# A change to a kernel

A Trainium2 kernel in raw Bass. Each change is traced through the code before it is run; then its result is given, and at the end why.

## The inputs

From the reference program:

~~~python
kernel_name = 'mk_adaln_d1_jaxref_r4_f8030c'
_drawn_inputs = setup_inputs
def setup_inputs(seed: int=0):
    np.random.seed(seed)
    _w = jnp.asarray
    def _L0_attn_setup():
        import jax, jax.numpy as jnp
        import numpy as np
        BATCH, SEQ, D_MODEL, D_STATE = (4, 1024, 512, 256)
        key = jax.random.key(seed)
        kx, kb, kc = jax.random.split(key, 3)
        x = jax.random.normal(kx, (BATCH, SEQ, D_MODEL), dtype=jnp.float32)
        B = jax.random.normal(kb, (D_STATE, D_MODEL), dtype=jnp.float32) * 0.01
        C = jax.random.normal(kc, (D_MODEL, D_STATE), dtype=jnp.float32) * 0.01
        D = jnp.zeros((D_MODEL,), dtype=jnp.float32)
        return {'x': x, 'B': B, 'C': C, 'D': D}
    _L0_attn_in = _L0_attn_setup()
    def _L0_ffn_setup():
        import jax, jax.numpy as jnp
        import numpy as np
        E = 8
        K = 2
        DIM = 512
        INTER = 352
        N_SHARED = 2
        STD = 0.02
        key = jax.random.key(seed)
        ks = jax.random.split(key, 9)
        B, S = (2, 512)
        return {'x': jax.random.normal(ks[0], (B, S, DIM), dtype=jnp.float32), 'gate_w': jax.random.normal(ks[1], (E, DIM), dtype=jnp.float32) * STD, 'router_bias': jnp.zeros((E,), dtype=jnp.float32), 'W1': jax.random.normal(ks[2], (E, DIM, INTER), dtype=jnp.float32) * STD, 'W3': jax.random.normal(ks[3], (E, DIM, INTER), dtype=jnp.float32) * STD, 'W2': jax.random.normal(ks[4], (E, INTER, DIM), dtype=jnp.float32) * STD, 'sw1': jax.random.normal(ks[5], (N_SHARED * INTER, DIM), dtype=jnp.float32) * STD, 'sw3': jax.random.normal(ks[6], (N_SHARED * INTER, DIM), dtype=jnp.float32) * STD, 'sw2': jax.random.normal(ks[7], (DIM, N_SHARED * INTER), dtype=jnp.float32) * STD}
    _L0_ffn_in = _L0_ffn_setup()
    _L0_c = _w((lambda *s: np.random.randn(*s).astype(np.float32) * 0.05)(1, 512))
    _L0_wmod = _w((lambda *s: np.random.randn(*s).astype(np.float32) * 0.05)(512, 6 * 512) * 512 ** (-0.5))
    _d = {'L0_attn_x': _L0_attn_in['x'], 'L0_attn_B': _L0_attn_in['B'], 'L0_attn_C': _L0_attn_in['C'], 'L0_attn_D': _L0_attn_in['D'], 'L0_ffn_gate_w': _L0_ffn_in['gate_w'], 'L0_ffn_router_bias': _L0_ffn_in['router_bias'], 'L0_ffn_W1': _L0_ffn_in['W1'], 'L0_ffn_W3': _L0_ffn_in['W3'], 'L0_ffn_W2': _L0_ffn_in['W2'], 'L0_ffn_sw1': _L0_ffn_in['sw1'], 'L0_ffn_sw3': _L0_ffn_in['sw3'], 'L0_ffn_sw2': _L0_ffn_in['sw2'], 'L0_c': _L0_c, 'L0_wmod': _L0_wmod}
    _x0 = _d['L0_attn_x']
    _d['L0_attn_x'] = jax.random.normal(jax.random.fold_in(jax.random.key(seed), 1), (1, 2048, 512), dtype=_x0.dtype)
    del _x0
    return _d
def setup_inputs(seed=0):
    import zlib
    import numpy as np
    out = dict(_drawn_inputs(seed))
    spreads = {'L0_attn_D': (0.0, 0.325), 'L0_ffn_router_bias': (0.0, 0.8)}
    factors = {'L0_attn_B': 6.532,
     'L0_attn_C': 6.521,
     'L0_ffn_gate_w': 8.0,
     'L0_ffn_W1': 7.96,
     'L0_ffn_W3': 7.806,
     'L0_ffn_W2': 7.794,
     'L0_ffn_sw1': 3.999,
     'L0_ffn_sw3': 3.911,
     'L0_ffn_sw2': 3.904}
    for name, (base, spread) in spreads.items():
        noise = np.random.default_rng([zlib.crc32(name.encode()), seed]).standard_normal(out[name].shape)
        drawn = base * np.exp(spread * noise) if base else spread * noise
        out[name] = jnp.asarray(drawn.astype(out[name].dtype))
    for name, factor in factors.items():
        out[name] = (out[name] * factor).astype(out[name].dtype)
    return out
~~~

## The kernel

This version passes the check below. Parts that the changes do not touch are left out, as marked.

~~~python
from contextlib import ExitStack
import concourse.bass as bass
from concourse import mybir
F32 = mybir.dt.float32
F32R = mybir.dt.float32r
BF16 = mybir.dt.bfloat16
I32 = mybir.dt.int32
U32 = mybir.dt.uint32
ALU = mybir.AluOpType
ACT = mybir.ActivationFunctionType
AX = mybir.AxisListType
P = 128
T, D, N, F, E = 2048, 512, 256, 352, 8
KD, KN = D // P, N // P
NT = T // P
NP = NT // 2
# ... lines 17 to 30 left out
CB = 2
NB = 2 * CB
# ... lines 33 to 50 left out
def build(nc, x, ccol, wmod, bt, ct, dvec, gwt, rb, w_all, consts, out):
    hs = nc.dram_tensor("hs_rows", (T, D), F32, kind="Internal").ap()
    xs = nc.dram_tensor("xs_rows", (E * R + P, D), F32, kind="Internal").ap()
    ys = nc.dram_tensor("ys_rows", (SMAX * P, D), F32, kind="Internal").ap()
    with ExitStack() as ctx:
        def sb(name, shape, dt=F32):
            return ctx.enter_context(nc.sbuf_tensor(name, shape, dt))
        def sem(name):
            return ctx.enter_context(nc.semaphore(name))
# ... lines 60 to 117 left out
        idxb = sb("idxb", [P, 2 * NB], U32)
# ... lines 119 to 147 left out
        hrow = [mods[:, 0:2, :], tmpa[:, :, :]]
        rowb = [raw[:, 2 * t * D:2 * t * D + 2 * D].rearrange("p (k d) -> p k d", k=2) for t in range(NB)]
# ... lines 150 to 172 left out
        s_bhi, s_blo = sem("s_bhi"), sem("s_blo")
        s_chi = sem("s_chi")
        s_sign, s_abs = sem("s_sign"), sem("s_abs")
        s_xu = sem("s_xu")
        s_fold = sem("s_fold")
        s_foldc = sem("s_foldc")
        s_a12 = sem("s_a12")
        chain = sem("chain")
        pchain = sem("pchain")
        s_bn1, s_st1, s_rs1, s_ve1 = sem("s_bn1"), sem("s_st1"), sem("s_rs1"), sem("s_ve1")
        s_mone, s_neg1, s_nm1 = sem("s_mone"), sem("s_neg1"), sem("s_nm1")
        s_bn2, s_st2, s_rs2, s_ve2 = sem("s_bn2"), sem("s_st2"), sem("s_rs2"), sem("s_ve2")
        s_t = sem("s_t")
        s_tT = sem("s_tT")
        s_thi = sem("s_thi")
        s_tlo = sem("s_tlo")
        s_stp = sem("s_stp")
        s_tanh = sem("s_tanh")
        s_shi = sem("s_shi")
        s_slo = sem("s_slo")
        s_xa, s_xb, s_xd = sem("s_xa"), sem("s_xb"), sem("s_xd")
        s_at = sem("s_at")
        s_x1 = sem("s_x1")
        s_u = sem("s_u")
        s_h2 = sem("s_h2")
        s_nat = sem("s_nat")
        s_h2T = sem("s_h2T")
        s_lg = sem("s_lg")
        s_gwh, s_gwl = sem("s_gwh"), sem("s_gwl")
        s_sc = sem("s_sc")
        s_rt = sem("s_rt")
        s_hrow = [sem("s_hrow"), sem("s_hrow_last")]
        s_w2g = sem("s_w2g")
        s_scat = sem("s_scat")
        s_rank = sem("s_rank")
        s_row, s_tab = sem("s_row"), sem("s_tab")
        s_pad = sem("s_pad")
        w_hi, w_raw, w_ready = [sem(f"w_hi{k}") for k in range(NW)], sem("w_raw"), sem("w_ready")
        q = {}
        for sec in "ASC":
            for n in ("xt", "xhi", "xlo", "up", "silu", "g", "gt", "ghi", "glo", "dn", "y", "idx"):
                q[sec, n] = sem(f"{n}_{sec}")
            q[sec, "xin"] = [sem(f"xin{j}_{sec}") for j in range(2)]
            q[sec, "ydma"] = [sem(f"ydma{j}_{sec}") for j in range(2)]
        s_gath = [sem(f"s_gath{j}") for j in range(2)]
        s_c2, s_c3, s_c4 = sem("s_c2"), sem("s_c3"), sem("s_c4")
        s_by, s_bx, s_bidx = sem("s_by"), sem("s_bx"), sem("s_bidx")
        s_brow = [sem(f"s_brow{t}") for t in range(NB)]
        s_b1, s_b2, s_b3, s_b4, s_bout = (sem(n) for n in ("s_b1", "s_b2", "s_b3", "s_b4", "s_bout"))
        block = ctx.enter_context(nc.Block())
        WM = [1, 0, 2, 4, 3, 5]
        SLOT, LOADED, MBANK = [0, 1, 2, 0, 1, 0], [16, 16, 16, 32, 32, 48], [0, 1, 0, 1, 7, 7]
        def iterations(eng, body, first=0):
            for it in range(first, 5):
                body(it, it, it)
            with eng.Fori(5, NP) as it:
                body(it, 5, NP - 1)
            for it in range(NP, NP + 3):
                body(it, it, it)
        at = [0]
        def value(eng, v):
            if isinstance(v, int):
                return v
            at[0] += 1
            reg = eng.alloc_register(f"value{at[0]}")
            eng.reg_mov(reg, v)
            return reg
# ... lines 240 to 251 left out
        def routes(lo, hi):
            return lo - 4 >= 0 and hi - 4 < NP
        def steps(eng, step, known, unrolled=False):
            for i in range(CB):
                for j in range(2):
                    step(i, j, None, "B")
# ... lines 258 to 276 left out
        def _(sp):
# ... lines 278 to 285 left out
            sp.dma_start(c_in[:, :], ccol).then_inc(l_small, 16)
            sp.dma_start(cst[:, :], consts).then_inc(l_small, 16)
            piece(0)
            sp.dma_start(x_all[:, 0:2, :], x_v[0][:, 0:2, :]).then_inc(l_x[0], 16)
            piece(1)
            sp.dma_start(x_all[:, 2:4, :], x_v[0][:, 2:4, :]).then_inc(l_x23, 16)
            sp.dma_start(btr, bt).then_inc(l_bt, 16)
            piece(2)
            sp.dma_start(cga[:, :, :], ct).then_inc(l_attn, 16)
            sp.dma_start(dbc, dvec.to_broadcast([P, D])).then_inc(l_attn, 16)
            piece(3)
            def shared(k):
                a, b = PIECES[k]
                sp.dma_start(raw[:, a:b], w_all[SHARED_A * P:(SHARED_A + 1) * P, a:b]).then_inc(l_w0[k], 16)
            shared(0)
            shared(1)
            piece(4)
            sp.wait_ge(s_mod, 3)
            tiles(1)
            piece(5)
            shared(2)
            sp.dma_start(gw[:, :, :], gwt).then_inc(l_gate, 16)
            sp.dma_start(rbias[:, :], rb.to_broadcast([P, E])).then_inc(l_gate, 16)
            sp.wait_ge(pchain, 3)
            sp.dma_start(ys[SMIN * P:, :].rearrange("(s p) d -> p s d", p=P),
                         zrow[:, :].unsqueeze(1).to_broadcast([P, SMAX - SMIN, D])).then_inc(s_pad, 16)
            sp.dma_start(xs[E * R:, :], zrow[:, :]).then_inc(s_pad, 16)
            sp.dma_start(xs[0:E * R, :].rearrange("(e r) d -> r e d", r=R)[0:P],
                         zrow[:, :].unsqueeze(1).to_broadcast([P, E, D])).then_inc(s_pad, 16)
            sp.wait_ge(s_mod, 6)
            for g in range(2, 4):
# ... lines 317 to 322 stand in the diff
                    sp.wait_ge(s_h2T, NP)
# ... lines 324 to 339 stand in the diff
                    sp.dma_start(hs[bass.ds(p * 2 * P, 2 * P), :].rearrange("(b p) d -> p b d", p=P),
                                 h2[:, :, :]).then_inc(s_nat, 16)
            sp.wait_ge(s_a12, 3)
            sp.wait_ge(s_colT, 1)
            iterations(sp, body)
            def next_b(s, j):
                row = row_of(s * 2 + (j + 3))
                sp.wait_ge(q["S", "xt"], s * 2 + (j + 2 + NB))
                load(xs, 1 - j, row)
            def next_c(s, j, tile):
                sp.wait_ge(q["S", "xt"], s * 2 + (j + 2 + NB))
                load(hs, 1 - j, tile * P)
            def row_of(n):
                return sp.value_load(ti[0:1, bass.ds(n + TB_ROW, 1)], min_val=0, max_val=E * R)
            def store_y(s, j):
                sp.wait_ge(q["S", "y"], s * 2 + (j + 1))
                sp.dma_start(ys[bass.ds(s * (2 * P) + j * P, P), :], ybuf[:, j, :]).then_inc(q["S", "ydma"][j], 16)
            def store_out(c, j):
                sp.wait_ge(s_c4, (c - CB) * 2 + (j + 1))
                sp.dma_start(out[bass.ds(c * (2 * P) + j * P, P), :], ybuf[:, j, :]).then_inc(q["C", "ydma"][j], 16)
            def store_first(t):
                sp.wait_ge(s_b4, t + 1)
                sp.dma_start(out[t * P:(t + 1) * P, :], rowb[t][:, 1, :]).then_inc(s_bout, 16)
            for t in range(2, NB):
                sp.wait_ge(q["S", "xt"], t - 1)
                load(hs, t % 2, t * P)
            sp.wait_ge(s_pad, 48)
            sp.wait_ge(s_scat, 64 * NP)
            sp.wait_ge(s_row, 1)
            for n in range(3):
                row = row_of(n)
                sp.wait_ge(q["S", "xt"], NB - 1 + n)
                load(xs, n % 2, row)
            sp.wait_ge(s_tab, 1)
            iters = pairs_of_b(sp)
            next_b(0, 0)
            next_b(0, 1)
            store_y(0, 0)
            with sp.Fori(1, iters - 2) as s:
                for j in range(2):
                    next_b(s, j)
                    store_y(s - 1 + j, 1 - j)
            next_b(iters - 2, 0)
            store_y(iters - 3, 1)
            for n in range(-3, 0):
                j = n % 2
                next_c(iters + (n - j) // 2, j, NB + n + 3)
                store_y(iters + (n - j) // 2 - 1 + j, 1 - j)
            for c in range(CB, NP):
                for j in range(2):
                    if 2 * c + j + 3 < NT:
                        next_c(iters + (c - CB), j, 2 * c + j + 3)
                    if c + j == CB:
                        store_y(iters - 1, 1)
                    elif 2 * c + j + 3 < NT:
                        store_out(c - 1 + j, 1 - j)
                    m = (c - CB) * 2 + j - 4
                    if 0 <= m < 2 * NB and m % 2 == 1:
                        store_first(m // 2)
            for c in (NP - 2, NP - 1):
                for j in range(2):
                    store_out(c, j)
            for j in range(2):
                sp.wait_ge(q["C", "ydma"][j], 16 * (NP - CB))
            sp.wait_ge(s_bout, 16 * NB)
        @block.gpsimd
        def _(pool):
# ... lines 407 to 411 left out
            def fetch_raw(row):
                pool.dma_start(raw[:, :], w_all[bass.ds(row * P, P), :]).then_inc(w_raw, 16)
            def fetch(row, off, pieces=range(NW)):
                for k in pieces:
                    a, b = PIECES[k]
                    pool.dma_start(whi[:, bass.ds(off + (SH + a), b - a)], w_all[bass.ds(row * P, P), a:b],
# ... lines 418 to 431 left out
            def low(n, off, pieces=range(NW)):
                raw_there, hi_there = value(pool, n * 16), value(pool, n * 16)
                for k in pieces:
# ... lines 435 to 439 left out
                    pool.tensor_tensor(wlo[:, bass.ds(off + (SH + a), b - a)], raw[:, a:b],
                                       whi[:, bass.ds(off + (SH + a), b - a)].bitcast(F32),
# ... lines 442 to 447 left out
            def with_d(p):
# ... lines 449 to 452 left out
                xp = x_all[:, bass.ds(p * 2, 2), :]
# ... lines 454 to 468 left out
            def body(it, lo, hi):
                if lo == 2:
                    times_d(1)
                    first_root(it, lo)
                if live(2, lo, hi):
                    p = it - 2
                    pool.wait_ge(s_st2, p * 2 + 2)
                    pool.tensor_tensor(ve2[:, :], mv2[:, :, 1], eps_t[:, :], ALU.add).then_inc(s_ve2, 1)
                    pool.wait_ge(s_ve2, p + 1)
                    if lo > 2:
                        pool.wait_ge(s_h2, p * 2)
                    pool.tensor_tensor(rs2[:, :], ve2[:, :], mhalf[:, :], ALU.pow).then_inc(s_rs2, 1)
                if live(0, lo, hi) and lo != 2:
                    first_root(it, lo)
                if lo == 2:
                    with_d(1)
                if lo > 2 and live(0, lo, hi):
                    times_d(it)
                    with_d(it)
                if lo == hi == 3:
                    pool.wait_ge(w_ready, NW)
                    fetch_raw(SHARED_B)
                    fetch(SHARED_B, WSZ)
                if lo in (NP, NP + 1):
                    pool.wait_ge(s_h2, (lo - 2) * 2 + 2)
                    low(1, WSZ, [[0, 1], [2]][lo - NP])
                if lo == NP + 2:
                    pool.wait_ge(w_ready, 2 * NW)
                    for t in range(2):
                        pool.wait_ge(q["S", "xin"][t], 16)
# ... lines 499 to 504 stand in the diff
                    for j in range(2):
                        for k in range(2):
                            pool.indirect_dma_start(
                                xs[:, :], bass.IndirectOffsetOnAxis(ap=idx4[last][:, 2 * j + k:2 * j + k + 1], axis=0),
                                hrow[last][:, j, :], None).then_inc(s_scat, 16)
                if lo == NP + 2:
# ... lines 511 to 519 stand in the diff
            pool.wait_ge(s_modc, 1)
            for j in range(2):
                pool.tensor_tensor(tmpa[:, j, :], tbuf[:, j, :], mods[:, 1, :], ALU.mult).then_inc(s_xa, 1)
            body(1, 1, 1)
            pool.wait_ge(s_xa, 2)
            pool.wait_ge(s_modc, 2)
            for j in range(2):
                pool.tensor_tensor(tmpa[:, j, :], tmpa[:, j, :], mods[:, 0, :], ALU.add).then_inc(s_xb, 1)
            pool.wait_ge(s_ga, 1)
            pool.wait_ge(l_attn, 32)
            pool.tensor_tensor(a12[:, 0, :], dbc, mods[:, 2, :], ALU.mult).then_inc(s_a12, 1)
            pool.wait_ge(s_a12, 1)
            pool.wait_ge(s_xb, 2)
            for j in range(2):
                pool.tensor_tensor(tmpa[:, j, :], tmpa[:, j, :], a12[:, 0, :], ALU.mult).then_inc(s_xu, 1)
            pool.wait_ge(s_xu, 2)
            pool.tensor_tensor(x_all[:, 0:2, :], x_all[:, 0:2, :], tmpa[:, :, :], ALU.add).then_inc(s_xd, 1)
            pool.tensor_tensor(a12[:, 1, :], a12[:, 0, :], mods[:, 0, :], ALU.mult).then_inc(s_a12, 1)
            pool.wait_ge(s_a12, 2)
            pool.tensor_tensor(a12[:, 0, :], a12[:, 0, :], mods[:, 1, :], ALU.mult).then_inc(s_a12, 1)
            pool.wait_ge(s_a12, 3)
            body(2, 2, 2)
            pool.wait_ge(s_gb, 1)
            pool.wait_ge(l_w0[NW - 1], 16)
            down_a = raw[:, WDN:WSZ].rearrange("p (m d) -> p m d", d=D)
            pool.tensor_tensor(down_a, down_a, mods[:, 5, :].unsqueeze(1).to_broadcast([P, KF, D]),
                               ALU.mult).then_inc(s_w2g, 1)
            times_d(2)
            with_d(2)
            iterations(pool, body, 3)
            def table(at, low_, high_):
                return pool.value_load(ti[0:1, bass.ds(at, 1)], min_val=low_, max_val=high_)
            def table(at, low_, high_):
                return pool.value_load(ti[0:1, bass.ds(at, 1)], min_val=low_, max_val=high_)
# ... lines 554 to 557 left out
            load(3, table(TB_ORDER + 1, 0, E), WSZ, NB)
            with pool.Fori(3, jend) as n:
                row = table(n + (TB_ORDER - 1), 0, E)
                fin = table(n + (TB_FIN - 2), NB, SMAX + NB)
                off = table(n + (TB_PAR + 1), 0, WSZ)
                pool.wait_ge(w_ready, (n + 1) * NW)
                load(n + 1, row, off, fin)
            iters = pairs_of_b(pool)
            stored, split = value(pool, iters * 16), value(pool, (jend + 1) * NW)
            pool.wait_ge(s_tab, 1)
            pool.wait_ge(w_ready, split)
            for j in range(2):
                pool.wait_ge(q["S", "ydma"][j], stored)
            def gather(c, j):
                m = (c - CB) * 2 + j
                known, used = value(pool, m * 2 + 2), value(pool, m - 1)
                pool.wait_ge(s_tab, 1)
                pool.wait_ge(q["C", "idx"], known)
                if not (isinstance(c, int) and c == CB):
                    pool.wait_ge(s_c2, used)
                for k, dst in ((0, tbuf), (1, xtf)):
                    pool.indirect_dma_start(dst[:, j, :], None, ys[:, :],
                                            bass.IndirectOffsetOnAxis(ap=idx[j][k][:, :], axis=0)
                                            ).then_inc(s_gath[j], 16)
            def gather_first(t, k):
                pool.wait_ge(s_bidx, 1)
                pool.indirect_dma_start(rowb[t][:, k, :], None, ys[:, :],
                                        bass.IndirectOffsetOnAxis(ap=idxb[:, 2 * t + k:2 * t + k + 1], axis=0)
                                        ).then_inc(s_brow[t], 16)
            for j in range(2):
                gather(CB, j)
            for c in range(CB + 1, NP):
# ... lines 590 to 597 stand in the diff
                act.wait_ge(q["S", "xt"], i * 2 + (j + 1))
                act.activation(xbh[:, j, :], src[:, :], ACT.Copy).then_inc(q["S", "xhi"], 1)
            def high_a(p, lo):
                act.wait_ge(s_h2T, p + 1)
                if lo > 3:
                    act.wait_ge(q["A", "up"], p * 2)
                for j in range(2):
                    act.activation(xah[:, j, :], h2_bank(lo, j)[:, :], ACT.Copy).then_inc(q["A", "xhi"], 1)
            def hidden(p, j, lo):
                n = p * 2 + (j + 1)
                act.wait_ge(q["A", "up"], n)
                if lo > 3 or j:
                    act.wait_ge(q["A", "g"], p * 2 + j)
                act.activation(s1[:, :], bank[2][:, E:E + F], ACT.Silu).then_inc(q["A", "silu"], 1)
                act.activation(lg[:, bass.ds(p * 2 + j, 1), :].rearrange("p a e -> p (a e)"), bank[2][:, 0:E],
                               ACT.Copy).then_inc(s_lg, 1)
                if lo == NP + 1 and j == 1:
                    high_a(NP - 1, lo)
                if lo == NP + 2 and j == 1:
                    high(0, 0, bank[6])
                    scores(NP - 1)
                act.wait_ge(q["A", "gt"], n)
                if lo > 3 or j:
                    act.wait_ge(q["A", "dn"], p * 2 + j)
                act.activation(gth[:, :], bank[4 + j][:, 0:FP], ACT.Copy).then_inc(q["A", "ghi"], 1)
            def scores(p):
                act.wait_ge(s_lg, p * 2 + 2)
                act.activation(sc[:, bass.ds(p * 2, 2), :], lg[:, bass.ds(p * 2, 2), :],
                               ACT.Sigmoid).then_inc(s_sc, 1)
            def first_weights(k):
                a, b = PIECES[k]
# ... lines 629 to 640 left out
            def normalise(it):
# ... lines 642 to 644 left out
                for j in range(2):
                    xt = x_all[:, bass.ds(it * 2 + j, 1), :].rearrange("p a d -> p (a d)")
# ... lines 647 to 681 left out
            act.wait_ge(l_small, 32)
            act.activation(sil[:, :], c_in[:, :], ACT.Silu).then_inc(s_sil, 1)
            def modulation(i):
                m = WM[i]
                act.wait_ge(s_mod, i + 1)
                act.activation(mods[:, m, :], bank[MBANK[i]][:, :], ACT.Identity,
                               bias=const("ones")[:, 0:1] if m in (1, 4) else zrow[:, 0:1]).then_inc(s_modc, 1)
            act.wait_ge(pchain, 3)
            def magnitude(i):
                act.wait_ge(s_sign, 1 if i == 2 else 2)
                act.activation(mods[:, WM[i], :], bank[MBANK[i]][:, :], ACT.Abs, scale=2.0).then_inc(s_abs, 1)
            modulation(0)
            modulation(1)
            turned(0, 1)
            normalise(1)
            magnitude(2)
            states(0, 1)
            act.wait_ge(s_cga, KN)
            act.activation(chi[:, :, :], cga[:, :, :], ACT.Copy).then_inc(s_chi, 1)
            modulation(3)
            first_weights(0)
            turned(1, 2)
            first_weights(1)
            modulation(4)
            normalise(2)
            states(1, 2)
            magnitude(5)
            act.wait_ge(l_gate, 32)
            act.activation(whi_a[:, :, 0:E], gw[:, :, :], ACT.Copy).then_inc(s_gwh, 1)
            iterations(act, body, 3)
            def result(i, j):
                act.wait_ge(q["S", "dn"], i * 2 + (j + 1))
                if isinstance(i, int) and i == CB:
                    act.wait_ge(s_scat, 64 * NP)
                else:
                    act.wait_ge(q["S", "ydma"][j], (i - CB) * 16)
                act.activation(ybuf[:, j, :], bank[5 + j][:, :], ACT.Copy).then_inc(q["S", "y"], 1)
            def step(i, j, c, sec):
                first, last = sec == "B" and i + j == 0, sec == "C" and isinstance(c, int) and c * 2 + j == NT - 1
                early = sec == "B" and i == 0
                def next_high():
                    if not first:
                        act.wait_ge(q["S", "up"], i * 2 + j)
                    high(i + j, 1 - j, bank[j])
                if not last and not early:
                    next_high()
                act.wait_ge(q["S", "up"], i * 2 + (j + 1))
                if first:
                    act.wait_ge(q["A", "g"], NT)
                else:
                    act.wait_ge(q["S", "g"], i * 2 + j)
                act.activation(s1[:, :], bank[2][:, 0:F], ACT.Silu).then_inc(q["S", "silu"], 1)
                if early:
                    next_high()
                act.wait_ge(q["S", "gt"], i * 2 + (j + 1))
                if first:
                    act.wait_ge(q["A", "dn"], NT)
                else:
                    act.wait_ge(q["S", "dn"], i * 2 + j)
                act.activation(gth[:, :], bank[4][:, 0:FP], ACT.Copy).then_inc(q["S", "ghi"], 1)
                if (sec == "S" and not (isinstance(i, int) and i + j == CB)) or (sec == "C" and isinstance(c, int) and c + j == CB):
                    result(i - 1 + j, 1 - j)
            def known():
                act.wait_ge(s_tab, 1)
                return pairs_of_b(act)
            steps(act, step, known)
        @block.tensor
        def _(pe):
# ... lines 750 to 780 left out
            def up(sec, i, j, off, there=None):
                xh, xl = (xah, xal) if sec == "A" else (xbh, xbl)
                pe.wait_ge(q[sec, "xlo"], i * 2 + (j + 1))
                for m in range(KD):
# ... lines 785 to 787 left out
                    for h in range(2):
                        if sec == "A":
# ... lines 790 to 792 left out
                        wh, wl = whi[:, bass.ds(w, n)], wlo[:, bass.ds(w, n)]
# ... lines 794 to 797 left out
                mm.then_inc(q[sec, "up"], 1)
            def down(sec, i, j, off, to, there=None):
                pe.wait_ge(q[sec, "glo"], i * 2 + (j + 1))
                if there:
                    pe.wait_ge(w_ready, there)
                for m in range(KF):
                    a = slice(m * P, (m + 1) * P)
                    w = off + (SH + WDN + m * D)
                    wh, wl = whi[:, bass.ds(w, D)], wlo[:, bass.ds(w, D)]
# ... lines 807 to 810 left out
                mm.then_inc(q[sec, "dn"], 1)
# ... lines 812 to 861 left out
            def body(it, lo, hi):
                if live(1, lo, hi):
                    turn_t(it - 1, lo)
                if live(3, lo, hi) and lo < NP + 2:
# ... lines 866 to 871 left out
                    elif lo > 3:
# ... lines 873 to 923 left out
                if routes(lo, hi) and lo < NP + 2:
# ... lines 925 to 953 left out
            def look_up(n, j):
                pe.reg_mov(off_b[j], pe.value_load(ti[0:1, bass.ds(n + TB_OFF, 1)], min_val=0, max_val=WSZ))
                need = pe.value_load(ti[0:1, bass.ds(n + TB_NEED, 1)], min_val=2 * NW, max_val=NW * (E + 2))
# ... lines 957 to 959 left out
            def step(i, j, c, sec):
                first, last = sec == "B" and i + j == 0, sec == "C" and isinstance(c, int) and c * 2 + j == NT - 1
                early = sec == "B" and i == 0
                off, before = WSZ, WSZ
                if sec != "B":
                    off = pe.snap(off_b[j], min_val=0, max_val=WSZ)
                    if not (isinstance(i, int) and i + j == CB):
# ... lines 967 to 974 left out
                if not last and not early:
# ... lines 976 to 981 left out
                up("S", i, j, off, [NW + 1, NW + 2] if sec == "B" else need_up)
# ... lines 983 to 988 left out
                else:
                    if isinstance(i, int):
                        if CB * 2 >= i * 2 + j - 2 > 0:
                            pe.wait_ge(s_by, i * 2 + j - 2)
                        elif i * 2 + j - 2 > 0:
                            pe.wait_ge(q["S", "y"], i * 2 + j - 2 - NB)
                    elif c is None or isinstance(c, int) and (c - CB) * 2 + j <= 2:
                        pe.wait_ge(q["S", "y"], i * 2 + (j - 2 - NB))
                    else:
                        pe.wait_ge(q["C", "y"], c * 2 + (j - 2 - NB))
                    down("S", i - 1 + j, 1 - j, before, 5, 2 * NW if before is WSZ else need_dn[1 - j])
                if sec == "B" and i + j == CB:
                    pe.wait_ge(s_tab, 1)
                    look_up(0, 0)
                elif sec == "S":
                    look_up(i * 2 + (j + 1 - NB), 1 - j)
                elif sec == "C" and isinstance(c, int) and c + j == CB:
# ... lines 1006 to 1012 left out
            pe.wait_ge(q["C", "y"], NT - 2 - NB)
            down("S", iters + (NP - 1), 1, pe.snap(off_b[1], min_val=0, max_val=WSZ), 5)
        @block.vector
        def _(dve):
# ... lines 1017 to 1049 left out
            def finish_a(p, j, lo):
                dve.wait_ge(q["A", "dn"], p * 2 + (j + 1))
                xt = x_all[:, bass.ds(p * 2 + j, 1), :].rearrange("p a d -> p (a d)")
                dve.tensor_tensor(xt, bank[j][:, :], xt, ALU.add).then_inc(q["A", "y"], 1)
            def route(p, lo, *which):
                pair = bass.ds(p * 2, 2)
                others = sel[:, :, :].unsqueeze(2).to_broadcast([P, 2, E, E])
                own = sel[:, :, :].unsqueeze(3).to_broadcast([P, 2, E, E])
                for n in which:
                    if n == 0:
                        dve.wait_ge(s_sc, p + 1)
                        ins = dve.tensor_tensor(sel[:, :, :], sc[:, pair, :],
                                                rbias[:, :].unsqueeze(1).to_broadcast([P, 2, E]), ALU.add)
                    else:
                        dve.wait_ge(s_rt, p * KR + n)
                    if n == 1:
                        ins = dve.tensor_tensor(ahead[:, :, :, E:2 * E], others, own, ALU.is_equal)
                    if n == 2:
                        ins = dve.tensor_tensor(ahead[:, :, :, 0:E], others, own, ALU.is_gt)
                    if n == 3:
                        ins = dve.tensor_tensor(ahead[:, :, :, E:2 * E], ahead[:, :, :, E:2 * E],
                                                lower[:, :, :].unsqueeze(1).to_broadcast([P, 2, E, E]), ALU.mult)
                    if n == 4:
                        ins = dve.tensor_reduce(rank[:, :, :], ahead[:, :, :, :], AX.X, ALU.add)
                    if n == 5:
                        ins = dve.tensor_scalar(mask[:, :, :], rank[:, :, :], 2.0, None, ALU.is_lt)
                    if n == 6:
                        ins = dve.tensor_tensor(oh[:, pair, :, :], rank[:, :, :].unsqueeze(2).to_broadcast([P, 2, 2, E]),
                                                which2, ALU.is_equal)
                    if n == 7:
                        dve.wait_ge(s_rank, p + 1)
                        ins = dve.tensor_tensor(rc[:, :, :], bank[7][:, 2 * E:4 * E].rearrange("p (t e) -> p t e", e=E),
                                                rbase[:, :].unsqueeze(1).to_broadcast([P, 2, E]), ALU.add)
                    if n == 8:
                        ins = dve.tensor_tensor(rbase[:, :], bank[7][:, 4 * E:5 * E], rbase[:, :], ALU.add)
                    if n == 9:
                        ins = dve.tensor_tensor(ra[:, :, :, :], rc[:, :, :].unsqueeze(2).to_broadcast([P, 2, 2, E]),
                                                oh[:, pair, :, :], ALU.mult)
# ... lines 1088 to 1095 stand in the diff
                            ins = dve.tensor_reduce(rows_of_pair, ra[:, :, :, :], AX.X, ALU.add)
                    ins.then_inc(s_rt, 1)
            r0 = slice(0, 1)
            S, J = SMAX, E + 2
            one = const("ones")[r0, 0:E]
            tl0 = tl[r0, :]
            total, last_n = cum[r0, E - 1:E], ordn[:, E - 1:E]
            steps_c = const("steps")[r0, :]
            def over(v, n):
                return v[r0, :].unsqueeze(1).to_broadcast([1, n, E])
            def per(c, n):
                return c.unsqueeze(2).to_broadcast([1, n, E])
            ge = big3[r0, 0:S * E].rearrange("o (s e) -> o s e", e=E)
            state = st[:, :, :].rearrange("p a b -> p (a b)")
            rows = state[r0, 0:S * E].rearrange("o (s e) -> o s e", e=E)
            nums = xtf[r0, 0, 0:S * E].rearrange("o (s e) -> o s e", e=E)
            done, used = (state[r0, S * E + n * J * E:S * E + (n + 1) * J * E].rearrange("o (s e) -> o s e", e=E)
                          for n in range(2))
            def table_rows():
                dve.wait_ge(s_rt, NP * KR)
                link(dve.scalar_tensor_tensor(nE[:, :], rbase[:, :], -float(P), const("eoff"), ALU.add, ALU.subtract))
                b3 = big3[:, 0:E * NT].rearrange("p (e t) -> p e t", e=E)
                link(dve.tensor_tensor(b3, nE[:, :].unsqueeze(2).to_broadcast([P, E, NT]),
                                       const("thr").unsqueeze(1).to_broadcast([P, E, NT]), ALU.is_gt), False)
                dve.wait_ge(chain, count[0])
                link(dve.tensor_reduce(tl[:, :], b3, AX.X, ALU.add))
                link(dve.tensor_scalar(ne[:, :], tl0, 1.0, None, ALU.min), False)
                link(dve.tensor_tensor_scan(cum[:, :], const("ones")[:, 0:E], tl[:, :], 0.0, ALU.mult, ALU.add), False)
                link(dve.tensor_scalar(lead[:, 0:E], tl[:, :], -float(P), float(P), ALU.mult, ALU.add), False)
                link(dve.tensor_scalar(rmt[:, :], nE[r0, :], -1.0, float(R - P), ALU.mult, ALU.add))
                link(dve.tensor_tensor(lead[:, 0:E], lead[:, 0:E], nE[:, :], ALU.add), False)
# ... lines 1127 to 1138 left out
            def table_rest():
                link(dve.tensor_scalar(tqi[:, :], tq[:, :], 0.0, None, ALU.add), False)
                link(dve.tensor_scalar(ti[:, TB_NEED:TB_NEED + S], tq[:, 0:S], float(NW), 2.0 * NW,
                                       ALU.mult, ALU.add), False)
                link(dve.tensor_scalar(ti[:, TB_NEED + S:TB_NEED + S + 1], last_n, float(NW), 2.0 * NW,
                                       ALU.mult, ALU.add), False)
                link(dve.tensor_scalar(ev[:, :], const("even")[r0, :], total, None, ALU.is_lt))
                link(dve.tensor_scalar(tqi[:, :], tqi[:, :], 1, None, ALU.bitwise_and), False)
                link(dve.tensor_reduce(tr[:, 0:1], ev[:, :], AX.X, ALU.add), False)
                link(dve.tensor_tensor(done, over(ordn, J), per(const("jseq")[r0, :], J), ALU.is_lt), False)
                link(dve.tensor_tensor(used, over(ordn, J), per(const("jseq0")[r0, :], J), ALU.is_le))
                link(dve.tensor_scalar(ti[:, TB_OFF:TB_OFF + S + 1], tqi[:, :], float(WSZ), None, ALU.mult), False)
                link(dve.tensor_scalar(ti[:, TB_ITERS:TB_ITERS + 1], tr[:, 0:1], -2.0, None, ALU.add), False)
                link(dve.tensor_scalar(ti[:, TB_JEND:TB_JEND + 1], last_n, 2.0, None, ALU.add), False)
                link(dve.tensor_tensor(used, used, over(tl, J), ALU.mult))
                link(dve.tensor_reduce(tr[:, 1:1 + J], done, AX.X, ALU.add), False)
                link(dve.tensor_reduce(tr[:, 1 + J:1 + 2 * J], used, AX.X, ALU.add))
                dve.tensor_copy(ti[:, TB_ORDER:TB_ORDER + J], tr[:, 1:1 + J])
                dve.tensor_scalar(ti[:, TB_FIN:TB_FIN + J], tr[:, 1 + J:1 + 2 * J], float(NB), None,
                                  ALU.add).then_inc(s_tab, 1)
# ... lines 1159 to 1170 left out
            def normalise(it, lo, after=lambda j: None):
# ... lines 1172 to 1175 left out
                for j in range(2):
                    xt = x_all[:, bass.ds(it * 2 + j, 1), :].rearrange("p a d -> p (a d)")
# ... lines 1178 to 1193 left out
            def first_stats(it, lo):
                if lo < 4:
                    dve.wait_ge([l_x[0], l_x23, l_x[1], l_x[1]][lo], 16)
                for j in range(2):
                    xt = x_all[:, bass.ds(it * 2 + j, 1), :].rearrange("p a d -> p (a d)")
# ... lines 1199 to 1207 left out
            def body(it, lo, hi):
                def between(*which):
                    if routes(lo, hi):
# ... lines 1211 to 1218 left out
                if live(2, lo, hi):
# ... lines 1220 to 1222 left out
                    for j in range(2):
                        xt = x_all[:, bass.ds(p * 2 + j, 1), :].rearrange("p a d -> p (a d)")
# ... lines 1225 to 1227 left out
                if live(2, lo, hi):
# ... lines 1229 to 1232 left out
                    for j in range(2):
                        xt = x_all[:, bass.ds(p * 2 + j, 1), :].rearrange("p a d -> p (a d)")
# ... lines 1235 to 1252 left out
                if live(2, lo, hi):
# ... lines 1254 to 1260 left out
                    for j in range(2):
                        xt = x_all[:, bass.ds(p * 2 + j, 1), :].rearrange("p a d -> p (a d)")
# ... lines 1263 to 1349 left out
            def routed():
# ... lines 1351 to 1369 left out
                dve.tensor_copy(idxb[:, :].rearrange("p (t k) -> p t k", k=2),
                                pos[:, 0:NB, :]).then_inc(s_bidx, 1)
            def offsets(c, j):
                if not (isinstance(c, int) and c == CB):
                    dve.wait_ge(s_gath[j], (c - CB) * 32)
                for k in range(2):
                    dve.tensor_copy(idx[j][k][:, :], pos[:, bass.ds(c * 2 + j, 1), k]).then_inc(q["C", "idx"], 1)
# ... lines 1377 to 1403 left out
                w = [wts[:, c * 2 + j:c * 2 + j + 1, k] for k in range(2)]
                dve.scalar_tensor_tensor(y, tbuf[:, j, :], w[0], bank[5 + j][:, :],
                                         ALU.mult, ALU.add).then_inc(q["C", "y"], 1)
                dve.wait_ge(q["C", "y"], n)
                dve.scalar_tensor_tensor(y, xtf[:, j, :], w[1], y, ALU.mult, ALU.add).then_inc(s_c2, 1)
                dve.wait_ge(s_c2, n)
                dve.tensor_tensor(y, y, mods[:, 5, :], ALU.mult).then_inc(s_c3, 1)
                dve.wait_ge(s_c3, n)
                dve.tensor_tensor(y, y, xt, ALU.add).then_inc(s_c4, 1)
            held = []
            def step(i, j, c, sec):
                first, last = sec == "B" and i + j == 0, sec == "C" and c * 2 + j == NT - 1
                early = sec == "B" and i == 0
                def next_lows():
                    if not first:
                        dve.wait_ge(q["S", "up"], i * 2 + j)
                    lows(i + j, 1 - j, bank[j])
                if not last and not early:
                    next_lows()
                if sec == "B" and i * 2 + j == 1:
                    dve.wait_ge(q["A", "y"], NT)
                    table_rows()
                s0 = sec == "S" and isinstance(i, int) and i + j == CB
                if s0:
                    routed()
                dve.wait_ge(q["S", "silu"], i * 2 + (j + 1))
                dve.wait_ge(q["S", "up"], i * 2 + (j + 1))
                if first:
                    dve.wait_ge(q["A", "gt"], NT)
                else:
                    dve.wait_ge(q["S", "gt"], i * 2 + j)
# ... lines 1435 to 1447 stand in the diff
                if first:
                    dve.wait_ge(q["A", "dn"], NT)
                else:
                    dve.wait_ge(q["S", "dn"], i * 2 + j)
                dve.tensor_tensor(gtl[:, :], bank[4][:, 0:FP], gth[:, :].bitcast(F32),
                                  ALU.subtract).then_inc(q["S", "glo"], 1)
                if sec == "B" and not first or s0:
                    finish_b(i * 2 + j - 1)
                if sec == "S" and isinstance(i, int) and i == CB + 1:
                    offsets(CB, j)
                if sec == "C" and c + j > CB:
                    finish(i - 1 + j, c - 1 + j, 1 - j, held[0])
                    if not last:
                        offsets(c + j, 1 - j)
            def known():
                held.append(pairs_of_b(dve))
                return held[0]
            route(NP - 1, NP + 3, *range(KM + 1))
            iters = steps(dve, step, known, True)
            finish(iters + (NP - 1), NP - 1, 1, iters)
def kernel(L0_attn_x, L0_attn_B, L0_attn_C, L0_attn_D, L0_ffn_gate_w, L0_ffn_router_bias, L0_ffn_W1,
           L0_ffn_W3, L0_ffn_W2, L0_ffn_sw1, L0_ffn_sw3, L0_ffn_sw2, L0_c, L0_wmod):
    import numpy as np
    import concourse.bacc as bacc
    from concourse.bass_utils import run_bass_kernel_spmd
    f = np.float32
    def chunks(a):
        return a.reshape(-1, P, a.shape[1]).transpose(1, 0, 2)
    packed = np.zeros((E + 2, P, WSZ), f)
    def pack(n, w1, w3, w2):
# ... lines 1478 to 1522 left out
~~~

## The check

Each version is built for the chip and then run in the instruction-level simulator with its race detector on. The run must end, and the outputs must be finite and agree with the reference within bounds. A version can fail by a data race, a semaphore race, a deadlock, NaN or inf, wrong values, a read of memory that it has not written, or a refusal by the build. The simulator fills memory that was never written with NaN and refuses most reads of bytes that still belong to an earlier tile.

## Change 1, to the kernel above

~~~diff
--- before.py
+++ after.py
@@ -317,6 +317,9 @@
                 tiles(g)
             def load(src, j, row):
                 sp.dma_start(xin[:, j, :], src[bass.ds(row, P), :]).then_inc(q["S", "xin"][j], 16)
+            def rows_of_pair(p, b):
+                sp.dma_start(hrow[b], hs[bass.ds(p * 2 * P, 2 * P), :].rearrange("(b p) d -> p b d", p=P)
+                             ).then_inc(s_hrow[b], 16)
             def body(it, lo, hi):
                 if lo == NP + 2:
                     sp.wait_ge(s_nat, NP * 16)
@@ -324,16 +327,16 @@
                     for t in range(2):
                         load(hs, t, t * P)
                     sp.wait_ge(s_xd, NP)
-                    sp.dma_start(hrow[1], hs[(NP - 1) * 2 * P:NP * 2 * P, :].rearrange("(b p) d -> p b d", p=P)
-                                 ).then_inc(s_hrow[1], 16)
-                if routes(lo, hi):
+                    rows_of_pair(NP - 2, 1)
+                    sp.wait_ge(s_scat, 64 * (NP - 2))
+                    rows_of_pair(NP - 1, 0)
+                elif routes(lo, hi):
                     p = it - 4
                     left = value(sp, p * 64)
                     sp.wait_ge(s_nat, p * 16 + 16)
                     if lo > 4:
                         sp.wait_ge(s_scat, left)
-                    sp.dma_start(hrow[0], hs[bass.ds(p * 2 * P, 2 * P), :].rearrange("(b p) d -> p b d", p=P)
-                                 ).then_inc(s_hrow[0], 16)
+                    rows_of_pair(p, 0)
                 if live(2, lo, hi):
                     p = it - 2
                     sp.wait_ge(s_h2, p * 2 + 2)
@@ -499,6 +502,8 @@
                     fetch_raw(0)
                 def scatter(p, last):
                     landed, known = 16 if last else value(pool, p * 16 + 16), value(pool, p * KR + KR)
+                    if isinstance(p, int) and p == NP - 1:
+                        landed = 16 * (NP - 1)
                     pool.wait_ge(s_fold, 1)
                     pool.wait_ge(s_hrow[last], landed)
                     pool.wait_ge(s_rt, known)
@@ -511,9 +516,9 @@
                     hi_part(0, lambda: pool.wait_ge(q["A", "up"], NT))
                     hi_part(1, lambda: None)
                 if routes(lo, hi):
-                    scatter(it - 4, 0)
+                    scatter(it - 4, lo == NP + 2)
                 if lo == NP + 2:
-                    scatter(it - 3, 1)
+                    scatter(it - 3, 0)
                     hi_part(2, lambda: pool.wait_ge(q["A", "dn"], NT))
             body(0, 0, 0)
             pool.wait_ge(s_t, 2)
@@ -590,8 +595,10 @@
                 for j in range(2):
                     gather(c, j)
                     n = (c - CB - 1) * 2 + j
-                    if n < 2 * NB:
-                        gather_first(n // 2, n % 2)
+                    if n == 0:
+                        gather_first(0, 0)
+                    if n + 1 < 2 * NB:
+                        gather_first((n + 1) // 2, (n + 1) % 2)
         @block.scalar
         def _(act):
             def high(i, j, src):
@@ -1088,8 +1095,10 @@
                     if n == 10:
                         ins = dve.tensor_reduce(pos[:, pair, :], ra[:, :, :, :], AX.X, ALU.add)
                     if n == 11:
-                        last = isinstance(p, int) and p == NP - 1
-                        if lo > 4 and not last:
+                        last = isinstance(p, int) and p == NP - 2
+                        if isinstance(p, int) and p == NP - 1:
+                            dve.wait_ge(s_scat, (NP - 2) * 64)
+                        elif lo > 4 and not last:
                             dve.wait_ge(s_scat, p * 64)
                         rows_of_pair = idx4[last][:, :].rearrange("p (t k) -> p t k", k=2)
                         with nc.allow_low_precision(reason="whole numbers under 2**24"):
@@ -1435,13 +1444,13 @@
                 if first:
                     route(NP - 1, NP + 3, *range(KM + 1, KR))
                 dve.tensor_tensor(gbuf[:, 0:F], s1[:, :], bank[3][:, 0:F], ALU.mult).then_inc(q["S", "g"], 1)
-                if sec == "B" and i * 2 + j == 1:
-                    table_rest()
                 m = (c - CB) * 2 + j - 3 if sec == "C" else -1
                 if 0 <= m < 2 * NB:
                     finish_first(m // 2, m % 2)
                 if early:
                     next_lows()
+                if sec == "B" and i * 2 + j == 1:
+                    table_rest()
                 if first:
                     finish_a(NP - 1, 1, NP + 3)
                 dve.wait_ge(q["S", "ghi"], i * 2 + (j + 1))
~~~

### Trace

1. Hunks in the diff's order.
 - SP, new `rows_of_pair(p, b)`: loads a pair of `hs` rows into `hrow[b]`, adds 16 to `s_hrow[b]`.
 - SP `body`, `lo == NP + 2`: pair NP-2 into `hrow[1]`, a wait on `s_scat`, pair NP-1 into `hrow[0]`; `if routes` becomes `elif`.
 - Pool `scatter`: `landed` is replaced for p == NP-1.
 - Pool `body`: pair 6 scatters from buffer 1, pair 7 from buffer 0 (`hrow`, `idx4`, `s_hrow`).
 - Pool gathers: `gather_first` is issued one slot earlier (`rowb`, `s_brow`).
 - DVE `route` n == 11: `idx4[1]` now belongs to pair 6, and pair 7 writes `idx4[0]` after a wait on `s_scat`.
 - DVE `step`: `table_rest()` moves behind `finish_first` and `next_lows`.

2. Trip numbers. T = 2048, so NT = 16 and NP = 8; CB = 2, NB = 4. `iterations` runs up to it = 4 unrolled, 5..7 in a `Fori` with lo = 5 and hi = 7, then 8, 9, 10 unrolled. `routes` holds for lo >= 4 and hi < 12, so pairs 0..6 route at it = 4..10. At it = 10 both pair 6 and pair 7 are scattered.

3. Do the `s_hrow` counts fit? SP's `rows_of_pair(p, 0)` runs at it = 4..9 for pairs 0..5, taking `s_hrow[0]` to 96. At it = 10 pair 6 takes `s_hrow[1]` to 16, then pair 7 takes `s_hrow[0]` to 112. Pool: pair 5 waits for 5*16+16 = 96. Pair 6 has `last` True and waits for 16 on `s_hrow[1]`. Pair 7 has `landed = 16 * (NP - 1)` = 112. A bool indexes these lists as 0 or 1. The counts agree, and no two loads on `s_hrow[0]` overlap unless the `s_scat` guard between them is weak.

4. Is the source in DRAM ready and the first use of `hrow[1]` safe? At lo == 10 SP has waited `s_nat` for NP*16 = 128, all eight stores, so dropping the `routes` branch's own `s_nat` wait loses nothing. `hrow[1]` is `tmpa`; `sp.wait_ge(s_xd, NP)` still stands before its load. No fault in that pair of bytes.

5. Can the new SP wait block for ever? It needs s_scat = 64*6 = 384, which pairs 0..5 supply (four indirect DMAs of 16 each per pair). Pool issues pair 5 at it = 9, waiting on `s_hrow[0]` >= 96, which SP issued in its own it = 9, and on `s_rt` for pair 5. Neither needs anything SP does after the wait. There is no cycle. DVE's wait for `(NP - 2) * 64` = 384 also needs only pairs 0..5.

6. Which increments can meet 384? `sp.wait_ge(s_scat, 64 * (NP - 2))` is meant to prove that pair 5's scatter finished reading `hrow[0]`. Pair 6's four scatters add to the same `s_scat`. What holds pair 6 back? In Pool's `scatter(6, True)` the waits are `s_fold`, `s_hrow[1]` >= 16, and `s_rt` >= 6*KR + KR. The `s_hrow[1]` load is issued by SP before SP reaches the 384 wait. The `s_rt` count comes from DVE's route(6), where n == 11 now has `last` True (p == NP - 2), so neither the new branch nor `elif lo > 4 and not last` waits on `s_scat`.

7. Did the earlier form have this? There pair 6 went to `hrow[0]` and `idx4[0]`, and SP waited for s_scat 6*64 = 384 before loading it, as DVE did before writing its indices. Pair 6's scatter therefore could not be issued until 384 had been reached by pairs 0..5 alone. Pair 7 could overlap pair 6, but the only later waits are for 64*NP = 512, the full total. Each `s_scat` wait had one set of increments that could satisfy it. The change removes that chain for 384.

8. Does some other path order pair 6's scatter after pair 5's completion? On Pool at it = 10 the printed waits ahead of it are `w_ready` for 2*NW, `q["S","xin"][t]` for 16, and `q["A","up"]` for NT inside `hi_part`. The xin loads come from SP before its 384 wait, and SP's last earlier `s_scat` wait was 5*64 = 320 at it = 9. `up` for section A depends on `xlo` and the weights. None of these printed lines waits for s_scat 384. Some of `hi_part` and of `low` is left out, and nothing is assumed about them. Being issued on the same Pool queue gives no order of completion: the Trainium skill's DMA page says two DMAs on the same engine are not ordered, and that two DMAs in flight sharing one semaphore can satisfy a count before the earlier one has landed.

9. Follow it: with pairs 0..4 done, s_scat = 320. Pair 5's four DMAs are short of 64 by a few engine increments; pair 6's first DMA supplies those. SP passes 384 and loads pair 7 over `mods[:, 0:2, :]` while pair 5 is still read from it. DVE likewise passes its 384 wait and rewrites `idx4[0]` under pair 5's indices. So the wait can be met by different increments, and the overwrite behind it is unordered. The time Pool spends before pair 6 makes wrong data unlikely in practice, yet time is no ordering.

10. Gathers. At n = 0, `gather_first(0, 0)` and `(0, 1)` go out together; n = 1 gives (1, 0), n = 6 gives (3, 1), and n >= 7 gives none. All eight slots are covered once. Each t has its own `s_brow[t]`; which count `finish_first` waits for is in lines left out, so whether 16 is waited for per k cannot be told.

11. `table_rest` now follows `next_lows` at i = 0, j = 1. `next_lows` needs `q["S","up"]` >= 1, produced by tensor step (0, 0), before any `s_tab` wait: `pe.wait_ge(s_tab, 1)` stands at i + j == CB in section B, step (1, 1). SP's `s_tab` wait follows its first three xs loads. `finish_a` there is for `first` only, a different step. No cycle appears; the body of `lows` is left out.

12. Weighing. Counts, operands and progress hold. The fault found is the 384 threshold on `s_scat`, shared by pair 5's and pair 6's scatters with nothing ordering them, on both SP and DVE. The detector should name the wait itself before the overwritten `hrow[0]` or `idx4[0]`; a data race is the second candidate. The forecast is a semaphore race.

Verdict before the run: it fails with a semaphore race (chance of passing: 17 in 100).

### Result

The version failed with a semaphore race.

~~~text
SemaphoreRace: Pool (I-801) increments semaphore 173:s_scat from 384 to 400 and is not ordered after SP (I-150)'s wait for it >= 384, which can be met by Pool (I-779) (incremented it to 336), Pool (I-782) (incremented it to 352), Pool (I-785) (incremented it to 368), Pool (I-788) (incremented it to 384) and also by Pool (I-782) (incremented it to 352), Pool (I-785) (incremented it to 368), Pool (I-788) (incremented it to 384) and this update: on hardware the wait may pass after either.
~~~

## Trying a fix

Steps 6 and 9 found this fault: Pool I-801 is pair 6's first scatter, I-779 to I-788 are pair 5's, and SP I-150 waits for 384. Making Pool wait for 384 before pair 6's scatter orders it for SP and DVE together, keeping the early load.

~~~diff
--- before.py
+++ after.py
@@ -505,4 +505,6 @@
                     if isinstance(p, int) and p == NP - 1:
                         landed = 16 * (NP - 1)
+                    elif last:
+                        pool.wait_ge(s_scat, 64 * (NP - 2))
                     pool.wait_ge(s_fold, 1)
                     pool.wait_ge(s_hrow[last], landed)
~~~

Pair 6's increments now follow all of pair 5's, so only pairs 0 to 5 can supply 384 to SP, DVE and Pool. Pair 5 is issued earlier on Pool and needs nothing behind the new wait, so no cycle appears. No total changes. The remaining risk is a fault hidden so far in the earlier gathers or the moved `table_rest`, whose partners `finish_first` and `lows` are left out. A pass is likely. Chance of passing: 85 in 100.

The patched version passed the check.

The run confirms that Pool's wait, in one added `elif last:` branch, removes the reported race; the patched version was not run on a chip. It cures the fault by real order, but orders more than the data needs: pair 6's scatter, reading `hrow[1]` and `idx4[1]`, can no longer overlap pair 5's. Pair 6's early load stays. The moved `gather_first` and `table_rest` passed together, not each alone.

## Why change 1 failed

The rule is from the tools and agrees with the Trainium skill's DMA page: an increment that a wait did not count is safe when ordered after the wait or after the increments counted. Before the change, reuse of buffer 0 held pair 6 behind 384 through its load and indices. A chip is exposed: DMAs sharing a semaphore can satisfy a count before the earlier one lands. Change 1 was not run on a chip.

The trace in hindsight. The forecast of a semaphore race was right. Steps 6, 7 and 9 decided it and hold; the message shows step 9's arithmetic in whole increments of 16. Step 8 left the unprinted parts of `hi_part` and `low` open, and the message settles that nothing there supplies the missing order. Steps 10 and 11 left `finish_first` and `lows` open; the patched version keeps both moves and passed the check. The overwrites of `hrow[0]` and `idx4[0]` that step 9 foresaw, which the message does not report, would follow from the same fault: once 384 can come only from pairs 0 to 5, SP's and DVE's waits do protect those bytes.

To carry over. When a change moves one of several DMA transfers on a shared semaphore to a second buffer, check whether that transfer was held back only by reuse of the first buffer, and whether its increments can now fill a partial threshold meant for the transfers before it.
